# Extra dense matmuls on TensorE between the inverse-x transforms and the first inverse-y unit of each tower layer

A Trainium2 kernel in raw Bass, reviewed for correctness before it was run.

## The reference

~~~python
import numpy as np
import jax
import jax.numpy as jnp
def _softmax(x, axis=-1):
    return jax.nn.softmax(x, axis=axis)
def _gelu(x):
    return jax.nn.gelu(x, approximate=True)
def _silu(x):
    return jax.nn.silu(x)
def _sigmoid(x):
    return jax.nn.sigmoid(x)
def _layernorm(x, axis=-1, eps=1e-05):
    m = jnp.mean(x, axis=axis, keepdims=True)
    v = jnp.var(x, axis=axis, keepdims=True)
    return (x - m) / jnp.sqrt(v + eps)
def _scatter_add(tgt, idx, src, axis=0):
    return tgt.at[idx].add(src)
def _segment_sum(src, seg, n):
    return jax.ops.segment_sum(src, seg, n)
kernel_name = 'mk_vit_tower_postln_d1_tok_img256_r4_4946d8'
def setup_inputs(seed: int=0):
    np.random.seed(seed)
    _w = jnp.asarray
    def _rec_inputs():
        import jax
        import jax.numpy as jnp
        _rk = jax.random.key(seed)
        x = -0.000928989 + 1.00043 * jax.random.normal(jax.random.fold_in(_rk, 1), (32, 64, 64, 1), jnp.float32)
        return x
    x = _rec_inputs()
    def _L0_tok_setup():
        import jax, jax.numpy as jnp
        import numpy as np
        L = 4
        M1 = 12
        M2 = 12
        BN_EPS = 1e-05
        def _fourier_layer(v, W1, W2):
            B, C, Sx, Sy = v.shape
            x_ft = jnp.fft.rfft2(v)
            out1 = jnp.einsum('bixy,ioxy->boxy', x_ft[:, :, :M1, :M2], W1)
            out2 = jnp.einsum('bixy,ioxy->boxy', x_ft[:, :, -M1:, :M2], W2)
            out_ft = jnp.zeros((B, C, Sx, Sy // 2 + 1), jnp.complex64)
            out_ft = out_ft.at[:, :, :M1, :M2].set(out1)
            out_ft = out_ft.at[:, :, Sx - M1:, :M2].set(out2)
            return jnp.fft.irfft2(out_ft, s=(Sx, Sy))
        key = jax.random.key(seed)
        ks = jax.random.split(key, 10)
        B, S, d_a, d_v, d_u = (16, 64, 3, 32, 1)
        return {'x': jax.random.normal(ks[0], (B, S, S, 1), jnp.float32), 'p_w': jax.random.normal(ks[1], (d_a, d_v), jnp.float32) * 0.3, 'p_b': jax.random.normal(ks[2], (d_v,), jnp.float32) * 0.1, 'fw1': jax.random.normal(ks[3], (L, d_v, d_v, M1, M2, 2), jnp.float32) * (1.0 / d_v), 'fw2': jax.random.normal(ks[4], (L, d_v, d_v, M1, M2, 2), jnp.float32) * (1.0 / d_v), 'w_w': jax.random.normal(ks[5], (L, d_v, d_v), jnp.float32) * (1.0 / np.sqrt(d_v)), 'w_b': jax.random.normal(ks[6], (L, d_v), jnp.float32) * 0.1, 'bn_g': jnp.ones((L, d_v), jnp.float32), 'bn_b': jnp.zeros((L, d_v), jnp.float32), 'q_w': jax.random.normal(ks[7], (d_v, d_u), jnp.float32) * 0.3, 'q_b': jax.random.normal(ks[8], (d_u,), jnp.float32) * 0.1}
    _L0_tok_all = _L0_tok_setup()
    _L0_tok_in = {k: v for k, v in _L0_tok_all.items() if k in ('p_w', 'p_b', 'fw1', 'fw2', 'w_w', 'w_b', 'bn_g', 'bn_b', 'q_w', 'q_b')}
    del _L0_tok_all
    def _L0_attn_setup():
        import jax, jax.numpy as jnp
        import numpy as np
        EMB, HEADS, DEPTH, SEQ, BATCH = (64, 8, 4, 2048, 4)
        DH = EMB // HEADS
        FF = 4 * EMB
        EPS = 1e-05
        def _layernorm(x, g, b):
            mu = x.mean(-1, keepdims=True)
            var = ((x - mu) ** 2).mean(-1, keepdims=True)
            return (x - mu) * jax.lax.rsqrt(var + EPS) * g + b
        def _linear_attn(x, Wq, Wk, Wv, Wo, bo):
            b, n, dm = x.shape
            split = lambda t: t.reshape(b, n, HEADS, DH).transpose(0, 2, 1, 3)
            scale = DH ** (-0.25)
            q = jax.nn.softmax(split(x @ Wq) * scale, axis=-1)
            k = jax.nn.softmax(split(x @ Wk) * scale, axis=-2)
            v = split(x @ Wv)
            context = jnp.einsum('bhnd,bhne->bhde', k, v)
            out = jnp.einsum('bhnd,bhde->bhne', q, context)
            out = out.transpose(0, 2, 1, 3).reshape(b, n, dm)
            return out @ Wo + bo
        def _forward(x, Wq, Wk, Wv, Wo, bo, ln1_g, ln1_b, W1, b1, W2, b2, ln2_g, ln2_b):
            for i in range(DEPTH):
                h = _layernorm(x, ln1_g[i], ln1_b[i])
                x = x + _linear_attn(h, Wq[i], Wk[i], Wv[i], Wo[i], bo[i])
                h = _layernorm(x, ln2_g[i], ln2_b[i])
                x = x + (jax.nn.gelu(h @ W1[i] + b1[i], approximate=False) @ W2[i] + b2[i])
            return x
        key = jax.random.key(seed)
        ks = jax.random.split(key, 8)
        w = lambda k, shape: jax.random.normal(k, shape, dtype=jnp.float32) * 0.02
        D = DEPTH
        return {'x': jax.random.normal(ks[0], (BATCH, SEQ, EMB), dtype=jnp.float32), 'Wq': w(ks[1], (D, EMB, EMB)), 'Wk': w(ks[2], (D, EMB, EMB)), 'Wv': w(ks[3], (D, EMB, EMB)), 'Wo': w(ks[4], (D, EMB, EMB)), 'bo': jnp.zeros((D, EMB), jnp.float32), 'ln1_g': jnp.ones((D, EMB), jnp.float32), 'ln1_b': jnp.zeros((D, EMB), jnp.float32), 'W1': w(ks[5], (D, EMB, FF)), 'b1': jnp.zeros((D, FF), jnp.float32), 'W2': w(ks[6], (D, FF, EMB)), 'b2': jnp.zeros((D, EMB), jnp.float32), 'ln2_g': jnp.ones((D, EMB), jnp.float32), 'ln2_b': jnp.zeros((D, EMB), jnp.float32)}
    _L0_attn_all = _L0_attn_setup()
    _L0_attn_in = {k: v for k, v in _L0_attn_all.items() if k in ('Wq', 'Wk', 'Wv', 'Wo', 'bo', 'ln1_g', 'ln1_b', 'W1', 'b1', 'W2', 'b2', 'ln2_g', 'ln2_b')}
    del _L0_attn_all
    def _L0_ffn_setup():
        import jax, jax.numpy as jnp
        import numpy as np
        B, A = (1024, 8)
        IN, OUT = (64, 64)
        SH1, SH2 = (64, 128)
        EH1, EH2 = (128, 64)
        E, TOPK = (4, 2)
        def _shared_mlp(x, W1, b1, W2, b2, W3, b3):
            h = jax.nn.relu(x @ W1 + b1)
            h = jax.nn.relu(h @ W2 + b2)
            return h @ W3 + b3
        def _experts_mlp(x, eW1, eb1, eW2, eb2, eW3, eb3):
            h = jax.nn.relu(jnp.einsum('baf,efh->ebah', x, eW1) + eb1[:, None, None, :])
            h = jax.nn.relu(jnp.einsum('ebah,ehg->ebag', h, eW2) + eb2[:, None, None, :])
            o = jnp.einsum('ebag,ego->ebao', h, eW3) + eb3[:, None, None, :]
            return jnp.moveaxis(o, 0, -1)
        key = jax.random.key(seed)
        ks = jax.random.split(key, 16)
        s = 0.05
        return {'x': jax.random.normal(ks[0], (B, A, IN), jnp.float32), 'sW1': jax.random.normal(ks[1], (IN, SH1), jnp.float32) * s, 'sb1': jnp.zeros((SH1,), jnp.float32), 'sW2': jax.random.normal(ks[2], (SH1, SH2), jnp.float32) * s, 'sb2': jnp.zeros((SH2,), jnp.float32), 'sW3': jax.random.normal(ks[3], (SH2, OUT), jnp.float32) * s, 'sb3': jnp.zeros((OUT,), jnp.float32), 'eW1': jax.random.normal(ks[4], (E, IN, EH1), jnp.float32) * s, 'eb1': jnp.zeros((E, EH1), jnp.float32), 'eW2': jax.random.normal(ks[5], (E, EH1, EH2), jnp.float32) * s, 'eb2': jnp.zeros((E, EH2), jnp.float32), 'eW3': jax.random.normal(ks[6], (E, EH2, OUT), jnp.float32) * s, 'eb3': jnp.zeros((E, OUT), jnp.float32), 'gW': jax.random.normal(ks[7], (IN, E), jnp.float32) * s, 'gb': jnp.zeros((E,), jnp.float32)}
    _L0_ffn_all = _L0_ffn_setup()
    _L0_ffn_in = {k: v for k, v in _L0_ffn_all.items() if k in ('sW1', 'sb1', 'sW2', 'sb2', 'sW3', 'sb3', 'eW1', 'eb1', 'eW2', 'eb2', 'eW3', 'eb3', 'gW', 'gb')}
    del _L0_ffn_all
    return {'x': x, 'L0_tok_p_w': _L0_tok_in['p_w'], 'L0_tok_p_b': _L0_tok_in['p_b'], 'L0_tok_fw1': _L0_tok_in['fw1'], 'L0_tok_fw2': _L0_tok_in['fw2'], 'L0_tok_w_w': _L0_tok_in['w_w'], 'L0_tok_w_b': _L0_tok_in['w_b'], 'L0_tok_bn_g': _L0_tok_in['bn_g'], 'L0_tok_bn_b': _L0_tok_in['bn_b'], 'L0_tok_q_w': _L0_tok_in['q_w'], 'L0_tok_q_b': _L0_tok_in['q_b'], 'L0_attn_Wq': _L0_attn_in['Wq'], 'L0_attn_Wk': _L0_attn_in['Wk'], 'L0_attn_Wv': _L0_attn_in['Wv'], 'L0_attn_Wo': _L0_attn_in['Wo'], 'L0_attn_bo': _L0_attn_in['bo'], 'L0_attn_ln1_g': _L0_attn_in['ln1_g'], 'L0_attn_ln1_b': _L0_attn_in['ln1_b'], 'L0_attn_W1': _L0_attn_in['W1'], 'L0_attn_b1': _L0_attn_in['b1'], 'L0_attn_W2': _L0_attn_in['W2'], 'L0_attn_b2': _L0_attn_in['b2'], 'L0_attn_ln2_g': _L0_attn_in['ln2_g'], 'L0_attn_ln2_b': _L0_attn_in['ln2_b'], 'L0_ffn_sW1': _L0_ffn_in['sW1'], 'L0_ffn_sb1': _L0_ffn_in['sb1'], 'L0_ffn_sW2': _L0_ffn_in['sW2'], 'L0_ffn_sb2': _L0_ffn_in['sb2'], 'L0_ffn_sW3': _L0_ffn_in['sW3'], 'L0_ffn_sb3': _L0_ffn_in['sb3'], 'L0_ffn_eW1': _L0_ffn_in['eW1'], 'L0_ffn_eb1': _L0_ffn_in['eb1'], 'L0_ffn_eW2': _L0_ffn_in['eW2'], 'L0_ffn_eb2': _L0_ffn_in['eb2'], 'L0_ffn_eW3': _L0_ffn_in['eW3'], 'L0_ffn_eb3': _L0_ffn_in['eb3'], 'L0_ffn_gW': _L0_ffn_in['gW'], 'L0_ffn_gb': _L0_ffn_in['gb']}
def reference(x, L0_tok_p_w, L0_tok_p_b, L0_tok_fw1, L0_tok_fw2, L0_tok_w_w, L0_tok_w_b, L0_tok_bn_g, L0_tok_bn_b, L0_tok_q_w, L0_tok_q_b, L0_attn_Wq, L0_attn_Wk, L0_attn_Wv, L0_attn_Wo, L0_attn_bo, L0_attn_ln1_g, L0_attn_ln1_b, L0_attn_W1, L0_attn_b1, L0_attn_W2, L0_attn_b2, L0_attn_ln2_g, L0_attn_ln2_b, L0_ffn_sW1, L0_ffn_sb1, L0_ffn_sW2, L0_ffn_sb2, L0_ffn_sW3, L0_ffn_sb3, L0_ffn_eW1, L0_ffn_eb1, L0_ffn_eW2, L0_ffn_eb2, L0_ffn_eW3, L0_ffn_eb3, L0_ffn_gW, L0_ffn_gb):
    import jax
    import jax.numpy as jnp
    def _L0_tok_ref(x, p_w, p_b, fw1, fw2, w_w, w_b, bn_g, bn_b, q_w, q_b):
        import jax, jax.numpy as jnp
        import numpy as np
        L = 4
        M1 = 12
        M2 = 12
        BN_EPS = 1e-05
        def _fourier_layer(v, W1, W2):
            B, C, Sx, Sy = v.shape
            x_ft = jnp.fft.rfft2(v)
            out1 = jnp.einsum('bixy,ioxy->boxy', x_ft[:, :, :M1, :M2], W1)
            out2 = jnp.einsum('bixy,ioxy->boxy', x_ft[:, :, -M1:, :M2], W2)
            out_ft = jnp.zeros((B, C, Sx, Sy // 2 + 1), jnp.complex64)
            out_ft = out_ft.at[:, :, :M1, :M2].set(out1)
            out_ft = out_ft.at[:, :, Sx - M1:, :M2].set(out2)
            return jnp.fft.irfft2(out_ft, s=(Sx, Sy))
        B, Sx, Sy, _ = x.shape
        gx = jnp.broadcast_to(jnp.linspace(0.0, 1.0, Sx, dtype=jnp.float32)[None, :, None, None], (B, Sx, Sy, 1))
        gy = jnp.broadcast_to(jnp.linspace(0.0, 1.0, Sy, dtype=jnp.float32)[None, None, :, None], (B, Sx, Sy, 1))
        h = jnp.concatenate([x, gx, gy], axis=-1)
        v = h @ p_w + p_b
        v = jnp.transpose(v, (0, 3, 1, 2))
        for i in range(L):
            W1 = fw1[i, ..., 0] + 1j * fw1[i, ..., 1]
            W2 = fw2[i, ..., 0] + 1j * fw2[i, ..., 1]
            x1 = _fourier_layer(v, W1, W2)
            x2 = jnp.einsum('bcxy,cd->bdxy', v, w_w[i]) + w_b[i][None, :, None, None]
            v = x1 + x2
            mean = jnp.mean(v, axis=(0, 2, 3), keepdims=True)
            var = jnp.var(v, axis=(0, 2, 3), keepdims=True)
            v = (v - mean) * jax.lax.rsqrt(var + BN_EPS)
            v = v * bn_g[i][None, :, None, None] + bn_b[i][None, :, None, None]
            if i < L - 1:
                v = jax.nn.relu(v)
        out = jnp.einsum('bcxy,cu->bxyu', v, q_w) + q_b
        return jnp.squeeze(out)
    def _L0_attn_ref(x, Wq, Wk, Wv, Wo, bo, ln1_g, ln1_b, W1, b1, W2, b2, ln2_g, ln2_b):
        import jax, jax.numpy as jnp
        import numpy as np
        EMB, HEADS, DEPTH, SEQ, BATCH = (64, 8, 4, 2048, 4)
        DH = EMB // HEADS
        FF = 4 * EMB
        EPS = 1e-05
        def _layernorm(x, g, b):
            mu = x.mean(-1, keepdims=True)
            var = ((x - mu) ** 2).mean(-1, keepdims=True)
            return (x - mu) * jax.lax.rsqrt(var + EPS) * g + b
        def _linear_attn(x, Wq, Wk, Wv, Wo, bo):
            b, n, dm = x.shape
            split = lambda t: t.reshape(b, n, HEADS, DH).transpose(0, 2, 1, 3)
            scale = DH ** (-0.25)
            q = jax.nn.softmax(split(x @ Wq) * scale, axis=-1)
            k = jax.nn.softmax(split(x @ Wk) * scale, axis=-2)
            v = split(x @ Wv)
            context = jnp.einsum('bhnd,bhne->bhde', k, v)
            out = jnp.einsum('bhnd,bhde->bhne', q, context)
            out = out.transpose(0, 2, 1, 3).reshape(b, n, dm)
            return out @ Wo + bo
        def _forward(x, Wq, Wk, Wv, Wo, bo, ln1_g, ln1_b, W1, b1, W2, b2, ln2_g, ln2_b):
            for i in range(DEPTH):
                h = _layernorm(x, ln1_g[i], ln1_b[i])
                x = x + _linear_attn(h, Wq[i], Wk[i], Wv[i], Wo[i], bo[i])
                h = _layernorm(x, ln2_g[i], ln2_b[i])
                x = x + (jax.nn.gelu(h @ W1[i] + b1[i], approximate=False) @ W2[i] + b2[i])
            return x
        return _forward(x, Wq, Wk, Wv, Wo, bo, ln1_g, ln1_b, W1, b1, W2, b2, ln2_g, ln2_b)
    def _L0_ffn_ref(x, sW1, sb1, sW2, sb2, sW3, sb3, eW1, eb1, eW2, eb2, eW3, eb3, gW, gb):
        import jax, jax.numpy as jnp
        import numpy as np
        B, A = (1024, 8)
        IN, OUT = (64, 64)
        SH1, SH2 = (64, 128)
        EH1, EH2 = (128, 64)
        E, TOPK = (4, 2)
        def _shared_mlp(x, W1, b1, W2, b2, W3, b3):
            h = jax.nn.relu(x @ W1 + b1)
            h = jax.nn.relu(h @ W2 + b2)
            return h @ W3 + b3
        def _experts_mlp(x, eW1, eb1, eW2, eb2, eW3, eb3):
            h = jax.nn.relu(jnp.einsum('baf,efh->ebah', x, eW1) + eb1[:, None, None, :])
            h = jax.nn.relu(jnp.einsum('ebah,ehg->ebag', h, eW2) + eb2[:, None, None, :])
            o = jnp.einsum('ebag,ego->ebao', h, eW3) + eb3[:, None, None, :]
            return jnp.moveaxis(o, 0, -1)
        all_out = _experts_mlp(x, eW1, eb1, eW2, eb2, eW3, eb3)
        shared = _shared_mlp(x, sW1, sb1, sW2, sb2, sW3, sb3)
        gates = jax.nn.softmax(x @ gW + gb, axis=-1)
        topv, topi = jax.lax.top_k(gates, TOPK)
        topw = jax.nn.softmax(topv, axis=-1)
        sel = jnp.take_along_axis(all_out, topi[:, :, None, :], axis=-1)
        gated = jnp.sum(sel * topw[:, :, None, :], axis=-1)
        return shared + gated
    h = _L0_tok_ref(x, L0_tok_p_w, L0_tok_p_b, L0_tok_fw1, L0_tok_fw2, L0_tok_w_w, L0_tok_w_b, L0_tok_bn_g, L0_tok_bn_b, L0_tok_q_w, L0_tok_q_b)
    h = _layernorm(h + _L0_attn_ref(h, L0_attn_Wq, L0_attn_Wk, L0_attn_Wv, L0_attn_Wo, L0_attn_bo, L0_attn_ln1_g, L0_attn_ln1_b, L0_attn_W1, L0_attn_b1, L0_attn_W2, L0_attn_b2, L0_attn_ln2_g, L0_attn_ln2_b), axis=-1)
    h = _layernorm(h + _L0_ffn_ref(h, L0_ffn_sW1, L0_ffn_sb1, L0_ffn_sW2, L0_ffn_sb2, L0_ffn_sW3, L0_ffn_sb3, L0_ffn_eW1, L0_ffn_eb1, L0_ffn_eW2, L0_ffn_eb2, L0_ffn_eW3, L0_ffn_eb3, L0_ffn_gW, L0_ffn_gb), axis=-1)
    return h
_drawn_inputs = setup_inputs
def setup_inputs(seed=0):
    import zlib
    import numpy as np
    out = dict(_drawn_inputs(seed))
    spreads = {'L0_tok_bn_g': (1.0, 0.2),
     'L0_tok_bn_b': (0.0, 0.1),
     'L0_attn_bo': (0.0, 0.1),
     'L0_attn_ln1_g': (1.0, 0.6),
     'L0_attn_ln1_b': (0.0, 0.8),
     'L0_attn_b1': (0.0, 0.62),
     'L0_attn_b2': (0.0, 0.1),
     'L0_attn_ln2_g': (1.0, 0.6),
     'L0_attn_ln2_b': (0.0, 0.8),
     'L0_ffn_sb1': (0.0, 0.8),
     'L0_ffn_sb2': (0.0, 0.1),
     'L0_ffn_sb3': (0.0, 0.1),
     'L0_ffn_eb1': (0.0, 0.8),
     'L0_ffn_eb2': (0.0, 0.551),
     'L0_ffn_eb3': (0.0, 0.1),
     'L0_ffn_gb': (0.0, 0.312)}
    factors = {'L0_tok_p_b': 8.0,
     'L0_tok_w_b': 8.0,
     'L0_attn_Wq': 8.0,
     'L0_attn_Wk': 8.0,
     'L0_attn_Wv': 6.052,
     'L0_attn_Wo': 6.668,
     'L0_attn_W1': 2.689,
     'L0_ffn_eW1': 2.77}
    for name, (base, spread) in spreads.items():
        noise = np.random.default_rng([zlib.crc32(name.encode()), seed]).standard_normal(out[name].shape)
        drawn = base * np.exp(spread * noise) if base else spread * noise
        out[name] = jnp.asarray(drawn.astype(out[name].dtype))
    for name, factor in factors.items():
        out[name] = (out[name] * factor).astype(out[name].dtype)
    return out
~~~

## The kernel before

This version passed the check below.

Parts that the change does not touch are left out, as marked.

~~~python
import numpy as np
import concourse.bass as bass
from concourse import mybir
from contextlib import ExitStack
LAYERS = 4
BATCH = 32
S = 64
CH = 32
MODES = 12
Q = 32
P = 128
PAIRS = BATCH // 2
EPS = 1e-5
T_FWD_Y, T_FRONT_Y, T_FWD_X, T_INV_X, T_INV_Y, T_AVERAGE, T_FIRST, T_PICK, T_SIGN, T_ALL = \
    0, 64, 128, 640, 896, 1024, 1152, 1280, 1312, 1313
N_WORK, N_LATE = 49 + 64, 192 + 128 + 128
N_TURN = 128 + 128
T_WORK, T_LATE, T_TURN, T_DRAM = T_ALL, T_ALL + N_WORK, T_ALL + N_WORK + N_LATE, T_ALL + N_WORK + N_LATE + N_TURN
W_CONV, W_PARAMS = 0, 128
PIXEL_ROWS, SPEC_ROWS = 19, 19
MIRROR = np.array([MODES] + list(range(1, MODES)))
def x_of(layout, quadrant, chunk):
# ... lines 23 to 60 left out
def constants():
# ... lines 62 to 69 left out
    fwd_y = np.tile(both_y.reshape(2, Q, Q).transpose(1, 0, 2).reshape(Q, 2 * Q), (4, 1))
# ... lines 71 to 100 left out
    average = np.tile(np.eye(CH), (4, 4)) / 4.0
# ... lines 102 to 106 left out
    sign = np.tile(np.repeat([1.0, -1.0], CH), 2)[:, None]
# ... lines 108 to 136 left out
def tower_layout(x, p_w, p_b, fw1, fw2, w_w, w_b, bn_g, bn_b, q_w, q_b):
# ... lines 138 to 151 left out
    conv = np.tile(w_w.transpose(1, 0, 2).reshape(CH, LAYERS * CH), (4, 1))
# ... lines 153 to 155 left out
    weights = np.concatenate([lift.reshape(P, P), conv, np.tile(params, (4, 1)), np.tile(w_w[-1].T, (4, 4))], axis=1)
# ... lines 157 to 163 left out
KEPT = {}
# ... lines 165 to 169 left out
def tower_kernel(nc, pixels, turned, weights, lift_rows, modes, table, grid, grid_spectra, tower_out):
    f32 = mybir.dt.float32
    ALU = mybir.AluOpType
    ACT = mybir.ActivationFunctionType
    X_AXIS = mybir.AxisListType.X
    L = LAYERS
    RING = 4
    KW = MODES * 2 * CH
    KYP = MODES // 2
    OCT = 4
    QUADS = 8
    UNITS = 4 * OCT
    FU = PAIRS // 2
    BLK = 16 * 2 * S
    PIECES, AFTER = 8, 12
    N_PARAMS = 3 * L + 2
    spec = nc.alloc_sbuf_tensor("spec", [P, PAIRS * S], f32)
    KEPT["spec"] = spec
    r_ky = nc.alloc_sbuf_tensor("r_ky", [P, RING * MODES * 2 * CH], f32)
    s_out = [nc.alloc_semaphore(f"s_out{q}") for q in range(OCT)]
    s_tokens = [nc.alloc_semaphore(f"s_tokens{q}") for q in range(OCT)]
    KEPT["room"], KEPT["s_out"], KEPT["s_tokens"] = r_ky, s_out, s_tokens
    with ExitStack() as ctx:
        def sb(name, shape):
            return ctx.enter_context(nc.sbuf_tensor(name, shape, f32))
        def sem(name):
            return ctx.enter_context(nc.semaphore(name))
        V = sb("V", [P, 16 * BATCH * S])
        MZ = sb("MZ", [P, MODES * 512])
        A = sb("A", [P, 8192])
# ... lines 200 to 205 left out
        ps = ctx.enter_context(nc.psum_tensor("ps", [P, 4096], f32))
# ... lines 207 to 223 left out
        T = [A[:, BLK * i:BLK * (i + 1)] for i in range(3)]
        Y = A[:, 6144:8192]
        G = [A[:, 2048 * i:2048 * (i + 1)] for i in range(4)]
        T3 = A[:, 0:6144].rearrange("p (s k b h c) -> p b h s k c", s=3, k=16, b=2, h=2)
        W = [t.rearrange("p (k n) -> p k n", n=2 * CH) for t in
# ... lines 229 to 234 left out
        TWIN = 2
        D = {k: t.rearrange("p (e x h n) -> p e x h n", e=2, x=MODES, h=2)
# ... lines 237 to 243 left out
        NO = 2 * MODES * BATCH
        left_over = A[:, 6144:6144 + 6 * 24]
        O = [A[:, 6144 + NO * k:6144 + NO * (k + 1)] if k < 2 else r_ky[:, NO * (k - 2):NO * (k - 1)] for k in range(KYP)]
        project, flat, half_way = MZ[:, 0:192], MZ[:, 256:512], MZ[:, 512:1536]
        def modes_of(i):
            return bank(i, 2).rearrange("p (h n) -> p h n", h=2)[:, :, 0:MODES * BATCH]
        def half_of_x(quad):
            return 4 * (1 - quad % 2) if quad < 2 else 4 * (quad % 2)
        def half_of_u(q, r):
# ... lines 253 to 279 left out
        s_X = sem("s_X")
        s_G = sem("s_G")
        s_half = sem("s_half")
        s_U = sem("s_U")
# ... lines 284 to 462 left out
        def _(dve):
# ... lines 464 to 486 left out
            for l in range(L):
# ... lines 488 to 532 left out
                def spread_x(quad, r0=0, r1=4):
                    dve.wait_ge(s_X, QUADS * l + quad + 1)
                    if quad >= 4:
                        dve.wait_ge(s_U, 2 * (UNITS * l + 4 * (quad // 2 - 1)))
                    nc.vector.transpose(G[quad % 4].rearrange("p (i x o) -> p i x o", i=4, o=CH)[:, :, 4 * r0:4 * r1],
                                        bank(half_of_x(quad), 4).rearrange("p (s i x) -> p i x s", i=4, x=16)[:, :, 4 * r0:4 * r1]
                                        ).then_inc(s_G, 1)
                def moments(q, r):
                    for m in range(4):
# ... lines 542 to 592 left out
            NB = MODES * BATCH
# ... lines 594 to 676 left out
        def _(pe):
            def dense(i, n):
                for _ in range(n):
                    nc.tensor.matmul(bank(i)[:, 384:512], average, tab[:, 0:P], start=True, stop=True)
# ... lines 681 to 696 left out
                                            start=False, stop=g == 2 and ri == 1)
            last.then_inc(s_lift, 1)
            dense(3, 3)
            pe.wait_ge(s_lspec, 1)
            pe.wait_ge(s_rows, 16)
            for g in range(3):
                if g == 1:
                    pe.wait_ge(s_lyt, 2)
                if g == 2:
                    pe.wait_ge(s_min, 1)
                    dense(4, 5)
                    pe.wait_ge(s_min, 2)
                for j in range(4):
                    for k in range(4):
                        rows = slice(Q * k, Q * k + SPEC_ROWS)
                        last = nc.tensor.matmul(bank((4 + 4 * g) % 8 + k)[Q * j:Q * (j + 1), :],
                                                l_spec[rows, P * g + Q * j:P * g + Q * (j + 1)], l_rows[rows, :],
                                                start=True, stop=True, tile_position=(Q * k, Q * j))
                last.then_inc(s_outer, 1)
            for l in range(L):
                layout = l % 2
                def forward_y_by_pairs(u):
                    at_least(pe, s_Y, PAIRS * (l - 1) + 2 * u)
                    for p in range(2):
                        pe.wait_ge(s_T, PAIRS * (l - 1) + 2 * u + p + 1)
                        slot, place = (2 * u + p) % 3, 1 - p if u % 3 == 1 else p
                        for yh in range(2):
                            for j in range(4):
                                for i in range(4):
                                    rows = slice(Q * i, Q * (i + 1))
                                    out = bank(i)[Q * j:Q * (j + 1), 256 * place:256 * (place + 1)]
                                    last = nc.tensor.matmul(out.rearrange("p (k c) -> p k c", k=8), fwd_y[rows, Q * yh:Q * (yh + 1)],
                                                            T3[rows, j // 2, yh, slot, 8 * (j % 2):8 * (j % 2) + 8, :],
                                                            start=yh == 0, stop=yh == 1, tile_position=(Q * i, Q * j))
                    last.then_inc(s_fy, 1)
                def forward_y(u):
                    at_least(pe, s_Y, PAIRS * (l - 1) + 2 * u)
                    pe.wait_ge(s_T, PAIRS * (l - 1) + 2 * u + 2)
                    slots = (slice(0, 2), slice(0, 3, 2), slice(1, 3))[u % 3]
                    for yh in range(2):
                        for j in range(4):
                            for i in range(4):
                                rows = slice(Q * i, Q * (i + 1))
                                last = nc.tensor.matmul(bank(i)[Q * j:Q * (j + 1), :].rearrange("p (s k c) -> p s k c", s=2, k=8),
                                                        fwd_y[rows, Q * yh:Q * (yh + 1)],
                                                        T3[rows, j // 2, yh, slots, 8 * (j % 2):8 * (j % 2) + 8, :],
                                                        start=yh == 0, stop=yh == 1, tile_position=(Q * i, Q * j))
                    last.then_inc(s_fy, 1)
                def forward_x(u, p):
                    pe.wait_ge(s_Y, PAIRS * (l - 1) + 2 * u + p + 1)
                    at_least(pe, s_S, FU * (l - 1) + (u if l == L - 1 else u - 1))
                    y = Y[:, 1024 * p:1024 * (p + 1)].rearrange("p (c s) -> p c s", s=Q)
                    pair = 1 - p if u % 3 == 1 else p
                    for ri in range(2):
                        last = nc.tensor.matmul(bank((4 if l == L - 1 else 4 + 2 * (u % 2)) + pair)[:, 0:MODES * CH], fwd_x[layout][ri],
                                                y[:, :, MODES * ri:MODES * (ri + 1)], start=ri == 0, stop=ri == 1)
                    last.then_inc(s_fx, 1)
                def convolve(unit, quadrants, banks):
                    q, r = unit // 4, unit % 4
                    for j in range(4):
                        for n, i in enumerate(quadrants):
                            rows = slice(Q * i, Q * (i + 1))
                            last = nc.tensor.matmul(bank(banks + n)[Q * j:Q * (j + 1), :], conv_w[l][rows, :],
                                                    Vm[rows, j, r, 512 * q:512 * (q + 1)], start=True, stop=True,
                                                    tile_position=(Q * i, Q * j))
                    last.then_inc(s_conv, 1)
                def convolve_piece(i):
                    pe.wait_ge(s_relu, PAIRS * (l - 1) + 4)
                    at_least(pe, s_csq, i)
                    convolve(i // 2, (2 * (i % 2), 2 * (i % 2) + 1), 6)
                def convolve_after(n):
                    if n == 0:
                        pe.wait_ge(s_relu, PAIRS * l)
                        pe.wait_ge(s_Y, PAIRS * l)
                    elif n == 1:
                        pe.wait_ge(s_S, FU * l)
                        pe.wait_ge(s_csq, PIECES)
                    else:
                        pe.wait_ge(s_csq, PIECES + n - 1)
                        pe.wait_ge(s_cbn, n - 1)
                    convolve(UNITS - AFTER + n, range(4), 4 * (n % 2))
                if l:
                    dense(7, 12)
                    pe.wait_ge(s_norm, l)
                    if l == L - 1:
                        pe.wait_ge(s_shift, 3)
                    forward_y_by_pairs(0)
                    for u in range(FU):
                        forward_x(u, 0)
                        forward_x(u, 1)
                        if u + 2 < FU:
                            forward_y(u + 1)
                        elif u + 1 < FU:
                            forward_y_by_pairs(u + 1)
                        if l == L - 1:
                            convolve_piece(u)
                    if l == L - 1:
                        for n in range(AFTER):
                            convolve_after(n)
                    pe.wait_ge(s_S, FU * l)
                def spectrum(k, ky):
                    return MZ[:, 512 * ky:512 * (ky + 1)].rearrange("p (i s) -> p i s", s=Q)
                def twice_convolved(k):
                    pe.wait_ge(s_twice, 1)
                    if k == 0:
                        pe.wait_ge(s_csq, PIECES + AFTER)
                        pe.wait_ge(s_cbn, AFTER)
                    at_least(pe, s_dot, k - 1)
                    for par in range(2):
                        for kxh in range(2):
                            rows = slice(64 * kxh, 64 * (kxh + 1))
                            out = bank(4 + 2 * (k % 2) + kxh)[64 * par:64 * (par + 1), 0:MODES * BATCH]
                            last = nc.tensor.matmul(out.rearrange("p (x i b) -> p i x b", x=MODES, b=2), conv_2[rows, :],
                                                    spectrum(k, 2 * k + par)[rows, :, 0:2 * MODES].rearrange("p i (x b) -> p i x b", b=2),
                                                    start=True, stop=True, tile_position=(64 * kxh, 64 * par))
                    last.then_inc(s_conv_k, 1)
                for k in range(KYP):
                    if l == 0:
                        pe.wait_ge(s_min, min(k + 3, KYP))
                    pe.wait_ge(s_rky, l * MODES + 2 * k + 2)
                    turns = 2 if l == L - 1 else 4
                    if l == L - 1 and k == 0:
                        pe.wait_ge(s_csq, PIECES + AFTER - 1)
                        pe.wait_ge(s_cbn, AFTER - 1)
                    if k >= turns:
                        if l == L - 1:
                            pe.wait_ge(s_osq, k - 1)
                        else:
                            pe.wait_ge(s_Z, KYP * l + k - 3)
                    twin = l < L - 1 and k >= TWIN
                    if twin:
                        pe.wait_ge(s_twin, (KYP - TWIN) * l + k - TWIN + 1)
                    for kx in range(MODES):
                        for par in range(2):
                            if twin:
                                at = 1024 * (k % 4) + 2 * BATCH * kx
                                last = nc.tensor.matmul(ps[64 * par:64 * (par + 1), at:at + 2 * BATCH], W[2 * k + par][:, kx, :],
                                                        D[k][:, par, kx].rearrange("p h n -> p (h n)"), start=True, stop=True,
                                                        tile_position=(0, 64 * par))
                                continue
                            for kxh in range(2):
                                rows = slice(64 * kxh, 64 * (kxh + 1))
                                ky = 2 * k + par
                                src = MZ[rows, 512 * ky:512 * (ky + 1)].rearrange("p (i s) -> p i s", s=Q)[:, :, 2 * kx:2 * kx + 2]
                                out = bank(2 * (k % turns) + kxh)[64 * par:64 * (par + 1), BATCH * kx:BATCH * (kx + 1)]
                                last = nc.tensor.matmul(out.rearrange("p (i b) -> p i b", b=2),
                                                        W[ky][rows, kx, :], src, start=True, stop=True,
                                                        tile_position=(64 * kxh, 64 * par))
                    last.then_inc(s_mix, 1)
                    if l == L - 1:
                        twice_convolved(k)
                if l == L - 1:
                    pe.wait_ge(s_dot, KYP - 1)
                    dense(5, 7)
                    pe.wait_ge(s_bn, 2 * l + 1)
                    nc.tensor.matmul(bank(0)[:, 0:3], average, acc[:, 47:50], start=True, stop=True).then_inc(s_avg, 1)
                    dense(5, 10)
                    break
                def inverse_x(quad):
                    base = half_of_x(quad)
                    for k in range(KYP):
                        if quad == 0:
                            pe.wait_ge(s_Z, KYP * l + max(k + 1, 4))
                        for par in range(2):
                            rows = slice(64 * par, 64 * (par + 1))
                            at = 512 * (base + 2 * par) + P * k
                            last = nc.tensor.matmul(ps[:, at:at + P], MZ[rows, 1024 * k + P * quad:1024 * k + P * (quad + 1)],
                                                    inv_x[layout][rows, :], start=True, stop=True, tile_position=(64 * par, 0))
                    last.then_inc(s_X, 1)
                def unit(q, r):
                    base = half_of_u(q, r)
                    def inverse_y(step):
                        for quad in range(2):
                            for h in range(2):
                                rows = slice(64 * h, 64 * (h + 1))
                                i = ((1, 3, 0, 2), (0, 2, 1, 3))[h][step]
                                x = Q * (16 * i + 4 * r)
                                at = 512 * (base + i) + 256 * quad + P * h
                                last = nc.tensor.matmul(ps[:, at:at + P], G[(2 * q + quad) % 4][rows, x:x + P], inv_y[rows, :],
                                                        start=step < 2 and quad == 0, stop=step >= 2 and quad == 1,
                                                        tile_position=(64 * h, 0))
                        return last
                    inverse_y(0)
                    inverse_y(1).then_inc(s_half, 1)
                    for half in range(2):
                        for j in range(4):
                            for i in range(4):
                                rows = slice(Q * i, Q * i + (Q if l else PIXEL_ROWS))
                                out = bank(base + i)[Q * j:Q * (j + 1), :].rearrange("p (s h n) -> p h s n", s=2, h=2)[:, half]
                                src = (Vm[rows, j, r] if l else l_pixels[rows, :])[:, 512 * q:512 * (q + 1)]
                                chunk = 4 * j + r
                                kernel = conv_w[l][rows, :] if l else lift_k[rows, CH * chunk:CH * (chunk + 1)]
                                nc.tensor.matmul(out, kernel, src.rearrange("p (s h n) -> p h s n", s=2, h=2)[:, half],
                                                 start=False, stop=False,
                                                 tile_position=(Q * i, Q * j))
                    pe.wait_ge(s_half, UNITS * l + 4 * q + r + 1)
                    inverse_y(2).then_inc(s_U, 1)
                    inverse_y(3).then_inc(s_U, 1)
                inverse_x(0)
                inverse_x(1)
                for q in range(OCT):
                    more = q + 1 < OCT
                    if l == 0 and q == 0:
                        pe.wait_ge(s_feat, 16)
                        pe.wait_ge(s_lift_k, 1)
                    pe.wait_ge(s_G, (QUADS + 1) * l + 2 * q + (3 if q else 2))
                    unit(q, 0)
                    if more:
                        at_least(pe, s_V, 2 * (UNITS * l + 4 * q))
                        if q == 0:
                            pe.wait_ge(s_G, (QUADS + 1) * l + 3)
                        inverse_x(2 * q + 2)
                    pe.wait_ge(s_V, 2 * (UNITS * l + 4 * q + (1 if more else 0)))
                    unit(q, 1)
                    if more:
                        pe.wait_ge(s_G, (QUADS + 1) * l + 2 * q + 4)
                    else:
                        pe.wait_ge(s_V, 2 * (UNITS * l + 4 * q + 1))
                    unit(q, 2)
                    pe.wait_ge(s_V, 2 * (UNITS * l + 4 * q + 2))
                    if more:
                        inverse_x(2 * q + 3)
                        pe.wait_ge(s_V, 2 * (UNITS * l + 4 * q + 3))
                    unit(q, 3)
                pe.wait_ge(s_bn, 2 * l + 1)
                nc.tensor.matmul(bank(0)[:, 0:12], average, small[:, 24:36], start=True, stop=True).then_inc(s_avg, 1)
                if l == L - 2:
                    pe.wait_ge(s_shift, 1)
                    for j in range(4):
                        last = nc.tensor.matmul(bank(2)[Q * j:Q * (j + 1), 0:1], conv_w[L - 1][0:Q, :], small[0:Q, 17:18],
                                                start=True, stop=True, tile_position=(0, Q * j))
                    last.then_inc(s_conv2, 1)
            pe.wait_ge(s_gain, 1)
            nc.tensor.matmul(bank(1)[:, 0:1], conv_t[0:Q, :], small[0:Q, 15:16], start=True, stop=True).then_inc(s_back, 1)
            pe.wait_ge(s_gather, 1)
            for k in range(KYP):
                for g in range(4):
                    last = nc.tensor.matmul(bank(4)[Q * g:Q * (g + 1), 0:256].rearrange("p (b s) -> p s b", s=Q)[:, 0:2 * MODES],
                                            project[:, Q * k:Q * (k + 1)],
                                            O[k].rearrange("p (s b) -> p s b", b=BATCH)[:, :, 8 * g:8 * (g + 1)],
                                            start=k == 0, stop=k == KYP - 1)
            last.then_inc(s_step, 1)
            pe.wait_ge(s_mproj, 1)
            for i in range(UNITS):
                if i == 2:
                    pe.wait_ge(s_gain, 2)
                    nc.tensor.matmul(bank(2)[:, 0:1], first, small[:, 16:17], start=True, stop=True).then_inc(s_pb, 1)
                    pe.wait_ge(s_pbias, 1)
                if i == 4:
                    pe.wait_ge(s_stepa, 1)
                    for h in range(2):
                        for g in range(4):
                            rows = slice(Q * g, Q * g + 2 * MODES)
                            last = nc.tensor.matmul(bank(4 + g)[:, P * h:P * (h + 1)], flat[rows, P * h:P * (h + 1)], last_y[rows, :],
                                                    start=h == 0, stop=h == 1, tile_position=(Q * g, 0))
                    last.then_inc(s_step, 1)
                if i == 8:
                    pe.wait_ge(s_stepa, 2)
                    pe.wait_ge(s_stepv, 1)
                    for part in range(2):
                        for b in range(4):
                            rows, cols = slice(Q * b, Q * b + 2 * MODES), slice(64 * (b % 2), 64 * (b % 2) + 64)
                            last = nc.tensor.matmul(bank(4 + b // 2)[cols, :].rearrange("p (g y) -> p g y", y=S),
                                                    last_x[rows, S * part:S * (part + 1)],
                                                    half_way[rows, :].rearrange("p (g a y) -> p a g y", a=2, y=S)[:, part],
                                                    start=part == 0, stop=part == 1, tile_position=(Q * b, 64 * (b % 2)))
                    last.then_inc(s_step, 1)
                at_least(pe, s_uv if i % 2 else s_ua, i // 2 - 1)
                q, r = i // 4, i % 4
                for m in range(4):
                    last = nc.tensor.matmul(bank(i % 4)[Q * m:Q * (m + 1), :], m_proj[:, :], Vm[:, m, r, 512 * q:512 * (q + 1)],
                                            start=True, stop=True)
                last.then_inc(s_proj, 1)
DEPTH = 4
EMB = 64
HEADS = 8
DH = EMB // HEADS
FF = 4 * EMB
TILES = BATCH * S // P
GROUPS = 4
GT = TILES // GROUPS
GP = GT // 2
GH = GT * HEADS
GW = GT * EMB
EXPERTS = 4
HID = 128
W_QV, W_K, W_O, W_1, W_2 = 0, 256, 384, 512, 768
W_LN, W_B1, W_BO, W_LAYER = 896, 900, 902, 904
E_1, E_2, E_3, E_S1, E_S2, E_S3 = 0, 512, 768, 896, 1024, 1152
E_G, E_B1, E_B2, E_SB1, E_SB2, E_GB, E_B3, E_SB3, E_ALL = 1216, 1224, 1228, 1230, 1231, 1232, 1236, 1748, 1749
def token_layout(Wq, Wk, Wv, Wo, bo, ln1_g, ln1_b, W1, b1, W2, b2, ln2_g, ln2_b):
    out = np.zeros((DEPTH, P, W_LAYER), np.float32)
    for l in range(DEPTH):
        for par in range(2):
            rows = slice(EMB * par, EMB * (par + 1))
            cols = EMB * par
            out[l, rows, W_QV + cols:W_QV + cols + EMB] = Wq[l]
            out[l, rows, W_QV + P + cols:W_QV + P + cols + EMB] = Wv[l]
            out[l, rows, W_K + cols:W_K + cols + EMB] = Wk[l]
            out[l, rows, W_O + cols:W_O + cols + EMB] = Wo[l]
            out[l, rows, W_1:W_1 + FF] = W1[l]
            out[l, rows, W_BO] = bo[l]
            out[l, rows, W_BO + 1] = b2[l]
            for i, v in enumerate((ln1_g, ln1_b, ln2_g, ln2_b)):
                out[l, rows, W_LN + i] = v[l]
        for c in range(2):
            out[l, :, W_2 + EMB * c:W_2 + EMB * (c + 1)] = W2[l, P * c:P * (c + 1)]
            out[l, :, W_B1 + c] = b1[l, P * c:P * (c + 1)]
    return out
def mixture_layout(sW1, sb1, sW2, sb2, sW3, sb3, eW1, eb1, eW2, eb2, eW3, eb3, gW, gb):
    out = np.zeros((P, E_ALL), np.float32)
    for par in range(2):
        rows = slice(EMB * par, EMB * (par + 1))
        for e in range(EXPERTS):
            out[rows, E_1 + HID * e:E_1 + HID * (e + 1)] = eW1[e]
        out[rows, E_S1 + EMB * par:E_S1 + EMB * (par + 1)] = sW1
        out[rows, E_S2:E_S2 + P] = sW2
        out[rows, E_SB1] = sb1
        out[rows, E_SB3] = sb3
        out[rows, E_G + EXPERTS * par:E_G + EXPERTS * (par + 1)] = gW
        for ep in range(2):
            out[rows, E_3 + EMB * ep:E_3 + EMB * (ep + 1)] = eW3[2 * ep + par]
            out[rows, E_B2 + ep] = eb2[2 * ep + par]
    for e in range(EXPERTS):
        out[:, E_2 + EMB * e:E_2 + EMB * (e + 1)] = eW2[e]
        out[:, E_B1 + e] = eb1[e]
        for t in range(TILES):
            at = E_B3 + EMB * (t % 8)
            out[EXPERTS * t + e, at:at + EMB] = eb3[e]
    out[:, E_S3:E_S3 + EMB] = sW3
    out[:, E_SB2] = sb2
    out[:, E_GB:E_GB + EXPERTS] = gb
    return out
def token_constants():
    own = np.tile(np.kron(np.eye(HEADS), np.ones((DH, DH))), (2, 2))
    mean = np.kron(np.eye(2), np.full((EMB, 1), 1.0 / EMB))
    prefer = np.tile(np.arange(EXPERTS, 0.0, -1.0), (P, 1))
    return np.concatenate([np.eye(P), own, np.eye(P) - np.kron(np.eye(2), np.full((EMB, EMB), 1.0 / EMB)), mean, prefer],
                          axis=1).astype(np.float32)
def token_kernel(nc, tower_out, layers, mixture, table, out):
    f32 = mybir.dt.float32
    ALU = mybir.AluOpType
    ACT = mybir.ActivationFunctionType
    X_AXIS = mybir.AxisListType.X
    SCALE = DH ** -0.25
    G = GROUPS
    NX = TILES * EMB
    spec, room, s_stored, s_u = (KEPT[k] for k in ("spec", "room", "s_out", "s_tokens"))
    with ExitStack() as ctx:
        def sb(name, shape):
            return ctx.enter_context(nc.sbuf_tensor(name, shape, f32))
        def sem(name):
            return ctx.enter_context(nc.semaphore(name))
        u0T = sb("u0T", [P, NX])
        xT = sb("xT", [P, NX])
        sqT = sb("sqT", [P, NX])
        h0T = sb("h0T", [P, NX])
        hT = sb("hT", [P, NX])
        qs = sb("qs", [P, NX])
        qe = sb("qe", [P, NX])
        ks = sb("ks", [P, NX])
        ke = sb("ke", [P, NX])
        kqT = sb("kqT", [P, GROUPS, 2, GW])
        vs = sb("vs", [P, NX])
        cx = sb("cx", [P, NX])
        mask = sb("mask", [P, NX])
        oT = sb("oT", [P, NX])
        gl = sb("gl", [P, 4 * NX])
        wl = sb("wl", [P, DEPTH, W_LAYER])
        wsum = sb("wsum", [P, DEPTH, 4])
        bcol = sb("bcol", [P, 2 * DEPTH + 1])
        wm = sb("wm", [P, E_ALL])
        cst = sb("cst", [P, 3 * P + 2 + EXPERTS])
        dev = sb("dev", [P, TILES])
        rdev = sb("rdev", [P, TILES])
        tiny = sb("tiny", [P, 2 + 4 * DEPTH + 3])
        st = sb("st", [P, 12, TILES])
        hst = sb("hst", [P, 4, TILES * HEADS])
        kst = sb("kst", [P, 4, TILES])
        gates = sb("gates", [P, 9, TILES * EXPERTS])
        ps = ctx.enter_context(nc.psum_tensor("tps", [P, 4096], f32))
        zT, zsq, nrm, coT, zb = qs, qe, ke, vs, ks
        ident, own, centre = (cst[:, P * i:P * (i + 1)] for i in range(3))
        mean, prefer = cst[:, 3 * P:3 * P + 2], cst[:, 3 * P + 2:3 * P + 2 + EXPERTS]
        turn, in_order, u0 = room[:, 0:P], room[:, P:2 * P], room[:, N_TURN:N_TURN + NX]
        def bank(g, i, at=0, n=GW):
            return ps[:, 512 * (2 * g + i) + at:512 * (2 * g + i) + at + n]
        def part(a, g, k=1):
            return a[:, k * GW * g:k * GW * (g + 1)]
        def stat(i, g):
            return st[:, i, GT * g:GT * (g + 1)]
        s_wl = [sem(f"s_wl{l}") for l in range(DEPTH)]
        s_wm = sem("s_wm")
        s_cst = sem("s_cst")
        s_link = sem("s_link")
        s_utr = sem("s_utr")
        s_uraw = sem("s_uraw")
        s_ucen = sem("s_ucen")
        s_u0T = sem("s_u0T")
        s_bcol = sem("s_bcol")
        s_bc = sem("s_bc")
# ... lines 1098 to 1162 left out
        MC = [23, 24, 25, 26, 35, 36, 37, 38]
        HALF = NX // 2
# ... lines 1165 to 1714 left out
_TOWER = ["p_w", "p_b", "fw1", "fw2", "w_w", "w_b", "bn_g", "bn_b", "q_w", "q_b"]
_ATTN = ["Wq", "Wk", "Wv", "Wo", "bo", "ln1_g", "ln1_b", "W1", "b1", "W2", "b2", "ln2_g", "ln2_b"]
_FFN = ["sW1", "sb1", "sW2", "sb2", "sW3", "sb3", "eW1", "eb1", "eW2", "eb2", "eW3", "eb3", "gW", "gb"]
def kernel(**inputs):
# ... lines 1719 to 1736 left out
    a = {k: nc.dram_tensor(k, v.shape, f32, kind="ExternalInput").ap() for k, v in arrays.items()}
    out = nc.dram_tensor("out_dram", (BATCH, S, S), f32, kind="ExternalOutput").ap()
    scratch = nc.dram_tensor("tower_out", (16, PAIRS * 512), f32, kind="Internal").ap()
# ... lines 1740 to 1745 left out
~~~

## The change

After the first two inverse-x transforms of a layer, TensorE has nothing to do until VectorE has transposed their results out of PSUM. The change fills that gap with the existing `dense` filler matmuls, so that the array stays busy and its clock stays up before the units start. Four fillers go to the half of PSUM that VectorE reaches second. Then, once `s_G` says the first transpose is over, five go to the half that it has released.

~~~diff
--- before.py
+++ after.py
@@ -893,8 +893,11 @@
                     inverse_y(2).then_inc(s_U, 1)
                     inverse_y(3).then_inc(s_U, 1)
                 inverse_x(0)
                 inverse_x(1)
+                dense(half_of_x(1) + 1, 4)
+                pe.wait_ge(s_G, (QUADS + 1) * l + 1)
+                dense(half_of_x(0) + 1, 5)
                 for q in range(OCT):
                     more = q + 1 < OCT
                     if l == 0 and q == 0:
                         pe.wait_ge(s_feat, 16)
~~~

## The check

The check is the build for the chip, then a run in the instruction-level simulator with its race detector on. The run must end, and the outputs must be finite and agree with the reference within bounds. The ways it can end:

A. it passes
B. a data race: two accesses to the same memory (SBUF, PSUM or DRAM) that nothing orders, a PSUM bank conflict among them
C. a semaphore race: a wait that different increments can meet, or an increment or clear that is not ordered with a wait and can change what the wait sees
D. deadlock or hang: instructions wait on each other for ever, whether the build finds the cycle, the simulator stops, or the run times out
E. NaN or inf turns up in an output or on the way
F. wrong values: finite, but they differ from the reference by more than the check allows
G. a read of memory that was never written or still holds another tile's data, or an access out of bounds
H. the build refuses the kernel: no space, an operand or instruction that the hardware rules do not allow, or a check of the builder such as low-precision accumulation
I. the chip stops the program with an error

## The review, before the run

**What the fillers touch.** `dense(i, n)` writes `bank(i)[:, 384:512]` on all 128 partitions with `start=True, stop=True`. From `half_of_x`, quad 0 gives 4 and quad 1 gives 0. The two new calls therefore write bank 1 (four times) and bank 5 (five times).

**Who else uses those columns.** `inverse_x` writes at `512 * (base + 2 * par) + P * k` for k = 0..5. With base 0 that is columns 0..767 and 1024..1791, so columns 384:512 of bank 1 (flat 896..1023) hold no transform result.

The reader takes more than that. `spread_x` transposes `bank(half_of_x(quad), 4).rearrange("p (s i x) -> p i x s", i=4, x=16)`. That is 2048 columns with s = 0..31 at step 64. Flat columns 896..1023 are s = 14 and 15, and VectorE reads them as padding. The filler and `spread_x(1)` share bytes, not only a bank.

**Order of the first filler against `spread_x(1)` (least trusted).** VectorE begins `spread_x(1)` after `dve.wait_ge(s_X, QUADS * l + quad + 1)`, that is s_X >= 8l+2. The last matmul of `inverse_x(1)` makes that increment. `dense(half_of_x(1) + 1, 4)` comes after it on TensorE, and none of its matmuls increments anything.

The `s_U` wait in `spread_x` applies only to `quad >= 4`. TensorE's next increment is `s_half` in `unit(0, 0)`, which itself stands behind s_G >= 9l+2 and so behind at least part of `spread_x(1)`. No semaphore can tell VectorE that the bank 1 fillers are over.

The new wait `s_G >= (QUADS + 1) * l + 1` stands after these four matmuls and holds back TensorE, not VectorE. Only the length of `spread_x(0)` keeps the two apart. That transpose covers 2048 PSUM elements per partition, roughly 2.2 µs. In that time TensorE must finish twelve fp32 matmuls plus four fillers, which is comparable and in any case not an ordering.

This holds in l = 0, 1 and 2; l = 3 breaks out earlier. The Trainium skill's page "PSUM — Partial Sum Buffer" says that a TensorE write and a VectorE read in one bank and quadrant at once are a collision, even at different columns.

**Second filler.** Bank 5 belongs to quad 0. The `s_G` counts (2 before `unit(0, 0)`, 3 before `inverse_x(2)`, 9 per layer) fit `spread_x(0)` whole, then `spread_x(1)` in two parts. So s_G >= 9l+1 means that banks 4..7 have been read. The next writer there is TensorE itself, in program order. Safe.

**Earlier users of bank 1.** The mode mixing for k = 4 used banks 0 and 1. `inverse_x(0)` waits up to s_Z >= 6l+6, so those reads are over. Safe.

**Written-bits.** `start=True` clears bank 1's bits but not its data. `inverse_x` uses only complete single-matmul groups and already clears the bits between its own column blocks. In bank 5, the unit's own start clears the bits again. Safe.

**Values.** `average` times `tab[:, 0:P]` is finite. The padding rows were already stale data, so `inv_y` must already ignore them. No NaN and no wrong result is expected from the filler values.

**Deadlock.** `spread_x(0)` needs only s_X >= 8l+1, which is incremented before the new wait. TensorE already waited for s_G >= 9l+2 a few lines later. No new cycle.

**Semaphore use.** `s_G` is raised by VectorE in `spread_x`, and the added threshold is monotone and below the next one. Safe.

**Shapes and build.** It is the same `dense` call as elsewhere, with 128 columns in one bank. Existing calls are ordered against readers of their bank, for example `dense(5, 7)` after `pe.wait_ge(s_dot, KYP - 1)`. The bank 1 call has no such order against its next reader.

Chances: A 6%, B 88%, C 1%, D 1%, E 1%, F 1%, G 1%, H 0.5%, I 0.5%.

Forecast: B

## The result

The version failed with a data race.

~~~text
PsumBankConflict: PSUM bank conflict (core 0): DVE READ(ps) and the earlier PE WRITE(ps) both use PSUM bank 1, partitions 0-31, and nothing orders them: the earlier instruction is PE instruction #290 and engine DVE is only synchronized with PE instructions through #286. Two engines may not access one 2048-byte PSUM bank within the same 32-partition quadrant at the same time, reads included and whether or not their bytes overlap (here partitions 0-127 on PE and 0-127 on DVE): the bank is one single-ported RAM per partition and the hardware does not arbitrate. On trn2 the NEFF runs to completion and NRT reports TRAINIUM_NC_ERROR_TYPE_PSUM_COLLISION (NRT_EXEC_COMPLETED_WITH_ERR, code 1004), a colliding read can return corrupted data and a colliding Activation or DVE write is mostly dropped; measured for every pairing of a PE write, an Activation read or write and a DVE read or write in one block, clean across quadrants and across banks. Order the two with a semaphore wait, or put them on different banks. (neuron-cc's scheduler fences such pairs, in a pass concourse does not run; Tile serializes the accesses to each PSUM bank.)
Prior Instruction I-1933 :  PE Matmult out=[dt.float32@ps_set+896:[[4096, 128], [1, 128]]] in=[dt.float32@tab_set:[[1313, 128], [1, 128]], dt.float32@tab_set+1024:[[1313, 128], [1, 128]]] start_tensor_calc=True stop_tensor_calc=True tile_size=(128, 128) tile_position=(0, 0) 
Current Instruction I-698 : DVE StreamTranspose wait:S[s_X]>=2 out=[dt.float32@A_set+2048:[[8192, 128], [512, 4], [1, 256]]] in=[dt.float32@ps_set:[[4096, 128], [16, 4], [1, 8], [64, 32]]]  update:S[s_G]++1
~~~

## The repair

A later version passed the same check. Against the failing version:

~~~diff
--- before.py
+++ after.py
@@ -887,20 +887,20 @@
                                 chunk = 4 * j + r
                                 kernel = conv_w[l][rows, :] if l else lift_k[rows, CH * chunk:CH * (chunk + 1)]
                                 nc.tensor.matmul(out, kernel, src.rearrange("p (s h n) -> p h s n", s=2, h=2)[:, half],
                                                  start=False, stop=False,
                                                  tile_position=(Q * i, Q * j))
                     pe.wait_ge(s_half, UNITS * l + 4 * q + r + 1)
                     inverse_y(2).then_inc(s_U, 1)
                     inverse_y(3).then_inc(s_U, 1)
                 inverse_x(0)
+                dense(half_of_x(1) + 1, 3)
                 inverse_x(1)
-                dense(half_of_x(1) + 1, 4)
                 pe.wait_ge(s_G, (QUADS + 1) * l + 1)
                 dense(half_of_x(0) + 1, 5)
                 for q in range(OCT):
                     more = q + 1 < OCT
                     if l == 0 and q == 0:
                         pe.wait_ge(s_feat, 16)
                         pe.wait_ge(s_lift_k, 1)
                     pe.wait_ge(s_G, (QUADS + 1) * l + 2 * q + (3 if q else 2))
                     unit(q, 0)
~~~

## Why

**The fault.** The change adds these lines after both transforms:

`inverse_x(0)`
`inverse_x(1)`
`dense(half_of_x(1) + 1, 4)`

`half_of_x(1)` is 0, so the four fillers write `bank(1)[:, 384:512]`, flat columns 896 to 1023. The tool prints the same place: `ps_set+896:[[4096, 128], [1, 128]]`.

VectorE's next reader of that bank is `spread_x(1)`. Its only wait that applies at this point is `dve.wait_ge(s_X, QUADS * l + quad + 1)`. The printed `S[s_X]>=2` fits only l = 0 and quad = 1, so the failing trip is the first layer. The increment that satisfies it is `last.then_inc(s_X, 1)`, on the last matmul of `inverse_x(1)`. The fillers come after that increment and carry none of their own, so the wait says nothing about them.

The numbers agree. VectorE is synchronized "through #286" and the offending write is "#290". Four instructions lie past the last ordered one, and the change put four fillers there.

The printed instruction reads `[[4096, 128], [16, 4], [1, 8], [64, 32]]`. That is eight of every sixteen x positions over s = 0 to 31, so it is the first part of `spread_x(1)`. It spans banks 0 to 3. Rows s = 14 and 15 start at columns 896 and 960, so some bytes are shared with the filler as well. The bank alone is enough for the message, which says "whether or not their bytes overlap".

The added `pe.wait_ge(s_G, (QUADS + 1) * l + 1)` does not help. It stands after the four fillers and makes TensorE wait for `spread_x(0)`; it does not make VectorE wait for the fillers.

**The repair.** The line that cures it is the move: `dense(half_of_x(1) + 1, 3)` now stands between `inverse_x(0)` and `inverse_x(1)`. Matmuls complete in program order, so the `s_X` increment at the end of `inverse_x(1)` now also covers the fillers. The existing wait of `spread_x(1)` thereby orders its read after them.

This is a real ordering and does not merely silence the check. It needs no new semaphore.

The fillers are also safe against earlier users of bank 1. `inverse_x(1)` itself writes flat columns 512 to 767, which lie in that bank, for k = 4 and 5 with par = 0, and has no wait of its own for quad 1. The moved fillers rest on the same earlier waits in `inverse_x(0)`.

Going from four fillers to three has nothing to do with the race. Four at the new place would be ordered the same way (not run). The `s_G` wait and `dense(half_of_x(0) + 1, 5)` are kept unchanged in the version that passed, so bank 5 was not at fault.

**Not settled.** No timing is shown, so how far the two accesses would have overlapped is open, and so is what the move does to the intended filling of the gap. The printed result names one conflict, in layer 0. Layers 1 and 2 have the same order of lines and would meet the same fault, but that run does not show them.

## On a chip

Yes, if the two accesses overlap in time. The Trainium skill, on its page "PSUM — Partial Sum Buffer", states that a TensorE write and a VectorE read in one bank and quadrant at once are not arbitrated, end with status 1004, and mostly give the reader wrong data even at disjoint columns; here that could spoil the transform results in flat columns 512 to 767, which lie in bank 1. Nothing shown says whether the busy time of `spread_x(0)` would in practice have kept them apart.

## The review in hindsight

The review was right. The step that decided it was to ask which increment VectorE waits for and where it stands among TensorE's instructions: "`dense(half_of_x(1) + 1, 4)` comes after it on TensorE, and none of its matmuls increments anything." It then looked for a later increment that could stand in and found none before `unit(0, 0)`. It also refused to take the new `s_G` wait as protection, since that wait "holds back TensorE, not VectorE".

It separated the two fillers correctly. The bank 5 call stayed as it was in the version that passed.

Its remark that only the length of `spread_x(0)` keeps the two apart rests on VectorE's order of work, which lies in lines left out above. The printed message neither confirms nor denies it, and the verdict does not depend on it. Its statement that the filler values do no harm as padding is borne out: the passing version writes the same columns with the same filler and agrees with the reference.

## What to carry to other kernels

When filler or warm-up matmuls are added, find the next engine that reads or writes their PSUM bank and check that the increment it waits for is on a matmul or a drain and comes after the fillers in program order. A wait placed on the writing engine after the write does not order a reader elsewhere. Unused columns of a bank are no refuge, because two engines conflict over a whole bank and quadrant. Where a later matmul in the same stream already signals the reader, placing the fillers ahead of it gives the order against that reader without another semaphore; whether the fillers still come after the bank's earlier users is a separate check.
